# A change to a kernel

A Trainium2 kernel in raw Bass. Each change is traced through the code before it is run; then its result is given, and at the end why.

## The inputs

The reference program's inputs, by name, type and shape:

~~~text
x: float32 [64, 64, 128]
ctx_512: float32 [64, 64, 64]
itok_BxS2xS_0_7: int32 [64, 64, 64]
L0_attn_Wq: float32 [128, 128]
L0_attn_bq: float32 [128]
L0_attn_Wk: float32 [128, 128]
L0_attn_bk: float32 [128]
L0_attn_Wv: float32 [128, 128]
L0_attn_bv: float32 [128]
L0_attn_Wbeta: float32 [16, 128]
L0_attn_bbeta: float32 [16]
L0_attn_Wo: float32 [128, 128]
L0_attn_bo: float32 [128]
L0_attn_wq_conv: float32 [128, 4]
L0_attn_bq_conv: float32 [128]
L0_attn_wk_conv: float32 [128, 4]
L0_attn_bk_conv: float32 [128]
L0_attn_wv_conv: float32 [128, 4]
L0_attn_bv_conv: float32 [128]
L0_attn_norm_w: float32 [8]
L0_xattn_proj_in: float32 [8, 256, 128]
L0_xattn_proj_out: float32 [8, 128, 256]
L0_ffn_ln1_w: float32 [128]
L0_ffn_ln1_b: float32 [128]
L0_ffn_ln2_w: float32 [128]
L0_ffn_ln2_b: float32 [128]
L0_ffn_w_qkv: float32 [128, 384]
L0_ffn_b_qkv: float32 [384]
L0_ffn_w_o: float32 [128, 128]
L0_ffn_b_o: float32 [128]
L0_ffn_w_gate: float32 [128, 8]
L0_ffn_w1: float32 [8, 128, 512]
L0_ffn_b1: float32 [8, 512]
L0_ffn_w2: float32 [8, 512, 128]
L0_ffn_b2: float32 [8, 128]
~~~

## The kernel

This version passes the check below. Parts that the changes do not touch are left out, as marked.

~~~python
from contextlib import ExitStack
import concourse.bass as bass
from concourse import mybir
F32 = mybir.dt.float32
F32R = mybir.dt.float32r
I32 = mybir.dt.int32
ALU = mybir.AluOpType
ACT = mybir.ActivationFunctionType
AX = mybir.AxisListType
P = 128
B, S, D = 64, 64, 128
NTOK = B * S
H, HD = 16, 8
TAPS = 4
GT = 512
G = NTOK // GT
GB = GT // S
TILES = GT // P
PAD = S + TAPS - 1
CH = GT // B
NCH = S // CH
HC = CH // 2
XE, XH = 8, 256
XC = XH // P
XK = 64
NE, FH = 8, 512
FC = FH // P
# ... lines 28 to 39 left out
def free2(g):
    return g + 1
def free1(g):
    return g + 2
def dram_ap(t, offset, dims):
    return bass.AP(tensor=t.tensor, offset=offset, ap=[list(d) for d in dims])
def decoder_layer(nc, a, out, debug=None):
    with ExitStack() as whole:
        def keep(name, shape, dt=F32):
            return whole.enter_context(nc.sbuf_tensor(name, shape, dt))
        def sem(name):
            return whole.enter_context(nc.semaphore(name))
        w = {
            "ident": keep("ident", [P, P]),
            "headsel": keep("headsel", [P, H]),
            "halfpow": keep("halfpow", [P, TILES * H]),
            "wT": keep("wT", [P, 4, P]),
            "wbT": keep("wbT", [P, H, HD]),
            "pinT": keep("pinT", [P, XE * XC, P]),
            "poutT": keep("poutT", [P, XE * XC, P]),
            "cols": keep("cols", [P, NCOL]),
            "taps": keep("taps", [P, 3, TAPS]),
# ... lines 62 to 69 stand in the diff
        weights_stage(nc, a, w, sem)
        w["gates_stored"], w["all_gates"] = sem("gates_stored"), 2 * 16 * GATE_TURNS
        w["bT"] = keep("bT", [P, S, B])
        with ExitStack() as early:
            for name, shape in (("vT", [P, S, B]),
                                ("kT", [P, S, B]), ("qT", [P, S, B])):
                w[name] = early.enter_context(nc.sbuf_tensor(name, shape, F32))
            project_stage(nc, a, w, sem)
            for name in ("krep", "qrep"):
                w[name] = [early.enter_context(nc.sbuf_tensor(f"{name}{i}", [P, HD, CH, B], F32)) for i in range(2)]
# ... lines 80 to 83 left out
            w["picks_in"] = sem("picks_in")
            scale_stage(nc, a, w, scr, sem)
            delta_stage(nc, a, w, scr, sem)
        w["x1"] = keep("x1", [P, G * TILES, D])
        w["x1T"] = keep("x1T", [P, NTOK])
        mix_in_stage(nc, a, w, sem)
# ... lines 90 to 97 stand in the diff
        w["logits"] = keep("logits", [P, G * TILES, NE])
        w["w1"] = [w["pinT"], w["poutT"]]
        w["w2"] = w["bT"][:].rearrange("p t b -> p (t b)")
        w["experts_in"] = sem("experts_in")
        attend_stage(nc, a, w, sem)
        if debug == "h":
            return dump_tok(nc, w["x1"], out, sem)
# ... lines 105 to 112 left out
def dump(nc, t, out, sem):
    s = sem("dump")
    with nc.Block() as block:
        @block.sync
        def _(sp):
            dst = dram_ap(out, 0, [[NTOK, P], [1, NTOK]])
            sp.dma_start(dst, t[:].rearrange("p a b -> p (a b)")).then_inc(s, 16)
            sp.wait_ge(s, 16)
def weights_stage(nc, a, w, sem):
    raw_in, col_in, made, set_up, turned, moved_even, moved_odd, folded = (
        sem(n) for n in ("raw_in", "col_in", "made", "set_up", "turned", "moved_even", "moved_odd", "folded"))
    with ExitStack() as ctx:
        raw = ctx.enter_context(nc.sbuf_tensor("raw", [P, 4, D], F32))
        raw_b = ctx.enter_context(nc.sbuf_tensor("raw_b", [H, D], F32))
        raw_pin = ctx.enter_context(nc.sbuf_tensor("raw_pin", [P, XE * XC, D], F32))
        raw_pout = ctx.enter_context(nc.sbuf_tensor("raw_pout", [P, XE, XH], F32))
        NT = 4 + XE * XC * 2
        bank = [ctx.enter_context(nc.psum_tensor(f"turn{i}", [P, 4, P], F32)) for i in range(2)]
        bank_b = ctx.enter_context(nc.psum_tensor("turn_b", [P, H], F32))
# ... lines 132 to 143 left out
        def _(act):
            for i, n in enumerate(COLS):
                act.dma_start(cols[:, i:i + 1], dram_ap(a[n], 0, [[1, P], [1, 1]])).then_inc(col_in, 16)
            for i, n in enumerate(("L0_attn_wk_conv", "L0_attn_wq_conv", "L0_attn_wv_conv")):
                act.dma_start(taps[:, i, :], a[n]).then_inc(col_in, 16)
            act.dma_start(cols[:, C_BETA:C_BETA + 1],
                          dram_ap(a["L0_attn_bbeta"], 0, [[1, H], [0, HD], [1, 1]])).then_inc(col_in, 16)
            act.dma_start(cols[:, C_NORMW:C_NORMW + 1],
                          dram_ap(a["L0_attn_norm_w"], 0, [[0, H], [1, HD], [1, 1]])).then_inc(col_in, 16)
            act.dma_start(w["bo_row"][:], dram_ap(a["L0_attn_bo"], 0, [[0, P], [1, D]])).then_inc(col_in, 16)
            for i in range(3):
                act.dma_start(cols[:, C_QKV + i:C_QKV + i + 1],
                              dram_ap(a["L0_ffn_b_qkv"], i * D, [[1, P], [1, 1]])).then_inc(col_in, 16)
            act.wait_ge(turned, 1)
            nc.scalar.copy(w["wT"][:], bank[0][:]).then_inc(moved_even, 1)
            for b in range(2, NT // 4, 2):
                act.wait_ge(turned, b + 1)
                t = 4 * (b - 1)
                dst = w["pinT"] if t < XE * XC else w["poutT"]
                nc.scalar.copy(dst[:, t % (XE * XC):t % (XE * XC) + 4, :], bank[0][:]).then_inc(moved_even, 1)
        @block.gpsimd
        def _(pool):
            ident, headsel = w["ident"], w["headsel"]
            nc.gpsimd.memset(ident[:], 0.0).then_inc(made, 1)
# ... lines 168 to 170 left out
            nc.gpsimd.affine_select(out=ident[:], in_=ident[:], compare_op=ALU.not_equal, fill=1.0, base=0,
                                    pattern=[[-1, P]], channel_multiplier=1).then_inc(set_up, 1)
            nc.gpsimd.affine_select(out=headsel[:], in_=headsel[:], compare_op=ALU.is_ge, fill=0.0, base=0,
                                    pattern=[[-HD, H]], channel_multiplier=1).then_inc(made, 1)
            pool.wait_ge(made, 3)
            nc.gpsimd.affine_select(out=headsel[:], in_=headsel[:], compare_op=ALU.is_ge, fill=0.0, base=HD - 1,
                                    pattern=[[HD, H]], channel_multiplier=-1).then_inc(set_up, 1)
        @block.tensor
        def _(pe):
            pe.wait_ge(set_up, 3)
            pe.wait_ge(raw_in, 7 * 16)
            for b in range(NT // 4):
                if b >= 2:
                    pe.wait_ge(moved_odd if b % 2 else moved_even, b // 2)
                for i in range(4):
                    t = 4 * b + i - 4
                    if b == 0:
                        src = raw[:, i, :]
                    elif t < XE * XC:
                        src = raw_pin[:, t, :]
                    else:
                        t -= XE * XC
                        src = raw_pout[:, t // XC, (t % XC) * P:(t % XC + 1) * P]
                    last = nc.tensor.transpose(bank[b % 2][:, i, :], src, w["ident"][:])
                last.then_inc(turned, 1)
            nc.tensor.transpose(bank_b[:], raw_b[:], w["ident"][0:H, 0:H]).then_inc(turned, 1)
        @block.vector
        def _(dve):
            for b in range(1, NT // 4, 2):
                dve.wait_ge(turned, b + 1)
                t = 4 * (b - 1)
                dst = w["pinT"] if t < XE * XC else w["poutT"]
                nc.vector.tensor_copy(dst[:, t % (XE * XC):t % (XE * XC) + 4, :], bank[1][:]).then_inc(moved_odd, 1)
            dve.wait_ge(turned, NT // 4 + 1)
            nc.vector.tensor_copy(w["wbT"][:], bank_b[:].unsqueeze(2).to_broadcast([P, H, HD])).then_inc(set_up, 1)
            dve.wait_ge(col_in, 16 * (len(COLS) + 9))
            for i in range(3):
                nc.vector.scalar_tensor_tensor(out=cols[:, C_FOLD + i:C_FOLD + i + 1], in0=cols[:, i:i + 1],
                                               scalar=taps[:, i, TAPS - 1:TAPS], in1=cols[:, 3 + i:4 + i],
                                               op0=ALU.mult, op1=ALU.add).then_inc(folded, 1)
# ... lines 211 to 225 left out
def project_stage(nc, a, w, sem):
# ... lines 227 to 233 left out
    with ExitStack() as ctx:
        def mem(name, shape):
            return [ctx.enter_context(nc.sbuf_tensor(f"{name}{i}", shape, F32)) for i in range(2)]
# ... lines 237 to 241 left out
        ps_t = [ctx.enter_context(nc.psum_tensor(f"ps_t{i}", [P, GT], F32)) for i in range(2)]
# ... lines 243 to 265 left out
                    last = nc.tensor.transpose(ps_t[j][:, i * P:(i + 1) * P], xs[j][:, i, :], w["ident"][:])
# ... lines 267 to 282 left out
        def _(act):
# ... lines 284 to 286 left out
            def copy_x(x, j):
                act.wait_ge(x_turned, x + 1)
                nc.scalar.activation(xT[j][:], ps_t[j][:], ACT.Identity).then_inc(xT_ready, 1)
# ... lines 290 to 312 left out
        def _(dve):
# ... lines 314 to 317 left out
            def group(g, j):
                for t in range(TAPS - 1):
                    for i in range(3):
# ... lines 321 to 329 left out
                        nc.vector.scalar_tensor_tensor(out=dst, in0=pad[j][:, i, :, t:t + S],
                                                       scalar=taps[:, i, t:t + 1], in1=conv[j][:, i, :, :],
                                                       op0=ALU.mult, op1=ALU.add).then_inc(taps_done, 1)
# ... lines 333 to 338 left out
def scale_stage(nc, a, w, scr, sem):
    (squared, summed, rooted, beta_rooted, guarded, inverted, spread, turned, rb_ready, k_scaled, v_scaled, q_scaled) = (
        sem("sc_" + n) for n in (
            "squared", "summed", "rooted", "beta_rooted", "guarded", "inverted", "spread", "turned", "rb_ready",
            "k_scaled", "v_scaled", "q_scaled"))
    CW = CH * B
    NN = 2 * TILES * H
    with ExitStack() as ctx:
        def mem(name, shape):
            return [ctx.enter_context(nc.sbuf_tensor(f"sc_{name}{i}", shape, F32)) for i in range(2)]
# ... lines 349 to 359 left out
        def _(sp):
            for c in range(NCH):
                sp.wait_ge(k_scaled, c + 1)
                sp.dma_start(scr["k_scr"][:, c * CW:(c + 1) * CW], chunk(kT, c)).then_inc(w["stored"][c], 16)
                sp.wait_ge(q_scaled, c + 1)
                sp.dma_start(scr["q_scr"][:, c * CW:(c + 1) * CW], chunk(qT, c)).then_inc(w["stored"][c], 16)
# ... lines 366 to 369 left out
        def _(act):
            for t, name in ((w["pick_w"], "ctx_512"), (w["pick_e"], "itok_BxS2xS_0_7")):
                for b2 in range(2):
                    src = dram_ap(a[name], b2 * XK * S, [[S, XK], [2 * XK * S, B // 2], [1, S]])
                    act.dma_start(t[b2 * XK:(b2 + 1) * XK, :, :], src).then_inc(w["picks_in"], 16)
# ... lines 375 to 380 left out
            def group(c, j):
# ... lines 382 to 386 left out
                if not isinstance(c, int) or c >= 2:
                    act.wait_ge(turned, c - 1)
# ... lines 389 to 393 left out
        def _(pe):
# ... lines 395 to 404 left out
            def group(c, j):
# ... lines 406 to 416 left out
                last.then_inc(turned, 1)
# ... lines 418 to 429 left out
        def _(dve):
            def invert(x, j):
                dve.wait_ge(rooted, x + 1)
                nc.vector.tensor_scalar(norm[j][:], norm[j][:], NORM_EPS, None, ALU.add).then_inc(guarded, 1)
                dve.wait_ge(guarded, x + 1)
                nc.vector.reciprocal(norm[j][:], norm[j][:]).then_inc(inverted, 1)
            def scale(c, j):
                dve.wait_ge(beta_rooted, c + 1)
                dve.wait_ge(turned, c + 1)
                dve.wait_ge(v_scaled, free2(c))
# ... lines 440 to 449 left out
def load_replicated(sp, w, scr, column, cb):
    for t, name in ((w["krep"], "k_scr"), (w["qrep"], "q_scr")):
        for i in range(HD):
            src = dram_ap(scr[name], column + i * NTOK, [[HD * NTOK, H], [0, HD], [1, CH * B]])
            sp.dma_start(t[cb][:, i, :, :].rearrange("p t b -> p (t b)"), src).then_inc(w["kq_in"][cb], 16)
def delta_stage(nc, a, w, scr, sem):
    kq_in, krep, qrep = w["kq_in"], w["krep"], w["qrep"]
    gates_stored = w["gates_stored"]
# ... lines 458 to 467 left out
    with ExitStack() as ctx:
        def mem(name, shape, n=2, dt=F32):
            return [ctx.enter_context(nc.sbuf_tensor(f"{name}{i}", shape, dt)) for i in range(n)]
# ... lines 471 to 481 left out
        ps_o = [ctx.enter_context(nc.psum_tensor(f"ps_o{i}", [P, 512], F32)) for i in range(2)]
        ps_g = ctx.enter_context(nc.psum_tensor("ps_g", [2 * XE, GC], F32))
        oT = w["bT"]
# ... lines 485 to 495 left out
        def _(act):
            act.sem_inc(o_copied, CREDIT)
            act.wait_ge(const, 3 * XE + 1)
            act.wait_ge(picks_in, 64)
            def store_gates(turn):
                act.wait_ge(gated, turn * XE + (XE + CREDIT))
                if turn:
                    act.wait_ge(gates_stored, turn * 32)
                nc.scalar.activation(gates[:], ps_g[:], ACT.Identity).then_inc(gates_copied, 1)
                act.wait_ge(gates_copied, turn + 1)
                for b2 in range(2):
                    dst = dram_ap(scr["gate_scr"], turn * (2 * GC) + b2 * S, [[NTOK, XE], [2 * S, PT], [1, S]])
                    act.dma_start(dst, gates[b2 * XE:(b2 + 1) * XE, :].rearrange("e (n s) -> e n s", s=S)
                                  ).then_inc(gates_stored, 16)
            def copy_outputs(hc):
                act.wait_ge(o_summed, done(hc))
                nc.scalar.activation(oT[:, hc * HC:(hc + 1) * HC, :].rearrange("p t b -> p (t b)"),
                                     ps_o[hc % 2][:, 0:HC * B], ACT.Identity).then_inc(o_copied, 1)
            for n in range(NIT * XE):
# ... lines 515 to 518 left out
                act.wait_ge(gated, free2(n))
# ... lines 520 to 528 left out
        def _(pool):
# ... lines 530 to 532 left out
            pool.wait_ge(const, XE + 1)
            for e in range(XE):
                for b2 in range(2):
                    nc.gpsimd.memset(esel[b2 * XK:(b2 + 1) * XK, e, b2, e:e + 1], 1.0).then_inc(const, 1)
            pool.wait_ge(const, 3 * XE + 1)
            pool.sem_inc(qs_made, CREDIT * HC)
            for t in range(S):
                hc, c = t // HC, t // CH
                if t % HC == 0:
                    pool.wait_ge(o_summed, free2(hc))
# ... lines 543 to 555 left out
        def _(dve):
            nc.vector.memset(state[0][:], 0.0).then_inc(empty, 1)
            dve.wait_ge(empty, 1)
            for t in range(S):
# ... lines 560 to 582 left out
                for i, b in enumerate(halves):
                    dve.wait_ge(state_op, t * OPS + 7 + i)
                    nc.vector.tensor_tensor(new[:, :, b], old[:, :, b], rise[:, :, b], ALU.add).then_inc(state_op, 1)
        @block.tensor
        def _(pe):
            pe.sem_inc(o_summed, CREDIT)
            pe.sem_inc(gated, CREDIT)
            pe.wait_ge(const, 3 * XE + 1)
            with pe.Fori(0, NIT) as it:
                for hc in range(4):
                    n = it * 4 + hc
                    pe.wait_ge(qs_made, n * HC + (HC + CREDIT * HC))
                    pe.wait_ge(o_copied, free2(n))
                    for i in range(HD):
                        last = nc.tensor.matmul(ps_o[hc % 2][:, 0:HC * B], w["ident"][:],
                                                qs[hc % 2][:, i, :, :].rearrange("p t b -> p (t b)"),
                                                start=(i == 0), stop=(i == HD - 1))
                    last.then_inc(o_summed, 1)
                    for e in range(2 * hc, 2 * hc + 2):
                        pe.wait_ge(weighed, it * XE + (e + 1))
                        if e == 0:
                            pe.wait_ge(gates_copied, it)
                        nc.tensor.matmul(ps_g[:], esel[:, e, :, :].rearrange("p b e -> p (b e)"), wsel[e % 2][:],
                                         start=(e == 0), stop=(e == XE - 1)).then_inc(gated, 1)
# ... lines 607 to 610 left out
class LayerNorm:
    def __init__(self, nc, ctx, sem, w, name):
        self.nc, self.w = nc, w
        self.stats, self.mean, self.var, self.rstd = (
            [ctx.enter_context(nc.sbuf_tensor(f"{name}_{what}{i}", [P, TILES, n], F32)) for i in range(2)]
            for what, n in (("stats", 6), ("mean", 2), ("var", 1), ("rstd", 1)))
        self.stats_done, self.mean_done, self.var_done, self.rstd_done = w["ln_sems"]
        self.before = G * w["ln_stages"]
        w["ln_stages"] += 1
    def moments(self, dve, y, j, g):
        for n in range(TILES):
            last = self.nc.vector.bn_stats(self.stats[j][:, n, :], y[:, n, :])
        last.then_inc(self.stats_done, 1)
        dve.wait_ge(self.stats_done, g + (1 + self.before))
        carry_dve(self.nc, self.w)
        for n in range(TILES):
            last = self.nc.vector.bn_aggr(self.mean[j][:, n, :], self.stats[j][:, n, :])
        last.then_inc(self.mean_done, 1)
        dve.wait_ge(self.mean_done, g + (1 + self.before))
        self.nc.vector.tensor_scalar(self.var[j][:], self.mean[j][:, :, 1:2], LN_EPS, None, ALU.add
                                     ).then_inc(self.var_done, 1)
# ... lines 632 to 636 left out
    def normalise(self, dve, y, dst, j, g):
        dve.wait_ge(self.rstd_done, g + (1 + self.before))
        for n in range(TILES):
            last = self.nc.vector.tensor_scalar(dst[:, n, :], y[:, n, :], self.mean[j][:, n, 0:1],
                                                self.rstd[j][:, n, :], ALU.subtract, ALU.mult)
        return last
def group_tiles(t, g):
    return t[:, bass.ds(g * TILES, TILES), :]
def group_cols(t, g):
    return t[:, bass.ds(g * GT, GT)]
def mix_in_stage(nc, a, w, sem):
    x_in = [sem("mi_x_in0"), sem("mi_x_in1")]
    (squared, summed, rooted, inverted, spread, turned, normed, projected, biased, added, x1_ready, x1_turned, x1T_ready, x1_kept) = (
        sem("mi_" + n) for n in (
            "squared", "summed", "rooted", "inverted", "spread", "turned", "normed", "projected", "biased", "added", "x1_ready",
# ... lines 652 to 654 left out
    with ExitStack() as ctx:
        def mem(name, shape):
            return [ctx.enter_context(nc.sbuf_tensor(f"mi_{name}{i}", shape, F32)) for i in range(2)]
        def bank(name, shape):
            return [ctx.enter_context(nc.psum_tensor(f"mi_{name}{i}", shape, F32)) for i in range(2)]
        xs = mem("xs", [P, TILES, D])
        sq = mem("sq", [P, GB, S])
        rms = mem("rms", [P, TILES * H])
        rexp = mem("rexp", [P, TILES * H, HD])
        on = mem("on", [P, GB, S])
        y = mem("y", [P, TILES, D])
        x1 = mem("x1", [P, TILES, D])
        ps_s = bank("ps_s", [P, 512])
        ps_r, = [ctx.enter_context(nc.psum_tensor("mi_ps_r", [P, GB, S], F32))]
        ps_y = bank("ps_y", [P, TILES, D])
        ps_t, = [ctx.enter_context(nc.psum_tensor("mi_ps_t", [P, TILES, P], F32))]
        ln = LayerNorm(nc, ctx, sem, w, "mi_ln")
# ... lines 672 to 675 left out
        def _(sp):
            def load(g, j):
                sp.dma_start(xs[j][:], x[bass.ds(g * GT, GT), :].rearrange("(n p) d -> p n d", p=P)
                             ).then_inc(x_in[j], 16)
            load(0, 0)
            load(1, 1)
            with sp.Fori(0, G // 2 - 1) as it:
                for j in range(2):
# ... lines 684 to 689 stand in the diff
                if not isinstance(x, int) or x >= 2:
                    act.wait_ge(summed, x - 1)
                nc.scalar.activation(sq[j][:], cols_of(w["bT"], x), ACT.Square).then_inc(squared, 1)
            def root(x, j):
                act.wait_ge(summed, x + 1)
                nc.scalar.activation(rms[j][:], ps_s[j][:, 0:TILES * H], ACT.Sqrt, bias=cols[:, C_EPS:C_EPS + 1],
                                     scale=1.0 / HD).then_inc(rooted, 1)
            def repeat(x, j):
                act.wait_ge(inverted, x + 1)
                nc.scalar.activation(rexp[j][:], rms[j][:].unsqueeze(2).to_broadcast([P, TILES * H, HD]), ACT.Identity
                                     ).then_inc(spread, 1)
            def group(g, j):
# ... lines 702 to 707 left out
                nc.scalar.activation(group_cols(w["x1T"], g), ps_t[:].rearrange("p n d -> p (n d)"), ACT.Identity
# ... lines 709 to 721 left out
        def _(pe):
            def add_squares(x, j):
# ... lines 724 to 726 left out
                for n in range(TILES):
                    last = nc.tensor.matmul(ps_s[j][:, n * H:(n + 1) * H],
# ... lines 729 to 731 left out
            def turn_norms(x, j):
# ... lines 733 to 735 left out
                for n in range(TILES):
                    last = nc.tensor.transpose(ps_r[:].rearrange("p b s -> p (b s)")[:, n * P:(n + 1) * P],
                                               rexp[j][:, n * H:(n + 1) * H, :].rearrange("p h d -> p (h d)"),
                                               w["ident"][:])
                last.then_inc(turned, 1)
            def project(x, j):
                pe.wait_ge(normed, x + 1)
                if not isinstance(x, int) or x >= 2:
                    pe.wait_ge(added, x - 1)
# ... lines 745 to 748 left out
            def group(g, j):
# ... lines 750 to 757 left out
                for n in range(TILES):
                    last = nc.tensor.transpose(ps_t[:, n, :], x1[j][:, n, :], w["ident"][:])
# ... lines 760 to 771 left out
        def _(dve):
# ... lines 773 to 775 left out
            def scale(x, j):
                dve.wait_ge(turned, x + 1)
# ... lines 778 to 780 left out
            def group(g, j):
                dve.wait_ge(biased, g + 1)
                dve.wait_ge(projected, g + 1)
                nc.vector.tensor_tensor(y[j][:], xs[j][:], ps_y[j][:], ALU.add).then_inc(added, 1)
                dve.wait_ge(added, g + 1)
                ln.moments(dve, y[j], j, g)
# ... lines 787 to 790 left out
                dve.wait_ge(x1_turned, free2(g))
                dve.wait_ge(x1_kept, free2(g))
                ln.normalise(dve, y[j], x1[j], j, g).then_inc(x1_ready, 1)
# ... lines 794 to 802 left out
        def _(pool):
            def add_bias(x, j):
                pool.wait_ge(x_in[j], (x - j) * 8 + 16)
                nc.gpsimd.tensor_tensor(xs[j][:], xs[j][:], w["bo_row"][:].unsqueeze(1).to_broadcast([P, TILES, D]),
                                        ALU.add).then_inc(biased, 1)
            def group(g, j):
                if not final(g):
                    add_bias(g + 1, 1 - j)
                ln.root(pool, w["halfpow"], j, g)
                pool.wait_ge(x1_ready, g + 1)
                if not isinstance(g, int):
                    carry_pool(nc, w)
                nc.gpsimd.tensor_copy(group_tiles(w["x1"], g), x1[j][:]).then_inc(x1_kept, 1)
# ... lines 816 to 822 stand in the diff
    NS = 8
    LAG = 4
    COPY_AT, TURN_AT, ADD_AT, NORM_AT = 5, 7, 9, 13
    NEXT_AT = 8
    BY_DVE = 1
    (hidden, relued, used, high, low_pool, low_dve, x_high, x_split, w_high, pin_split, pout_split, sum_copied,
     turned, added, x2_ready, stats_done) = (sem("xa_" + n) for n in (
         "hidden", "relued", "used", "high", "low_pool", "low_dve", "x_high", "x_split", "w_high", "pin_split",
         "pout_split", "sum_copied", "turned", "added", "x2_ready", "stats_done"))
    with ExitStack() as ctx:
        def mem(name, shape, n=2, dt=F32):
            return [ctx.enter_context(nc.sbuf_tensor(f"xa_{name}{i}", shape, dt)) for i in range(n)]
        def bank(name, shape, n):
            return [ctx.enter_context(nc.psum_tensor(f"xa_{name}{i}", shape, F32)) for i in range(n)]
        gates = mem("gates", [P, XE, GT])
        hid = mem("hid", [P, GT], NB)
# ... lines 839 to 846 stand in the diff
        ln = LayerNorm(nc, ctx, sem, w, "xa_ln")
        block = ctx.enter_context(nc.Block())
        def wait(eng, semaphore, value):
            if not isinstance(value, int) or value > 0:
                eng.wait_ge(semaphore, value)
        def wait_low(eng, g, m):
            if m % NB == BY_DVE:
                wait(eng, low_dve, g * (NJ // NB) + (m // NB + 1))
            else:
# ... lines 856 to 867 stand in the diff
                    load(it * 2 + (j + 2), j)
        @block.tensor
        def _(pe):
            def product(out, weights, m, operand, start, stop):
                (w_hi, w_lo), (o_hi, o_lo) = weights, operand
                nc.tensor.matmul(out, w_hi[:, m, :], o_hi, start=start, stop=False)
                nc.tensor.matmul(out, w_hi[:, m, :], o_lo, start=False, stop=False)
                return nc.tensor.matmul(out, w_lo[:, m, :], o_hi, start=False, stop=stop)
            def turn(x, j):
                pe.wait_ge(sum_copied, x + 1)
# ... lines 878 to 884 stand in the diff
                    pe.wait_ge(pout_split, m // 4 + 1)
                wait_low(pe, g, m)
                if m == 0 and (not isinstance(g, int) or g >= 2):
                    pe.wait_ge(sum_copied, g - 1)
                product(ps_o[j][:], (pout_hi, pout_lo), m, (hid_hi[m % NS][:], hid_lo[m % NS][:]),
                        m == 0, m == NJ - 1).then_inc(used, 1)
# ... lines 891 to 904 left out
            pe.sem_inc(turned, CREDIT)
# ... lines 906 to 909 left out
        @block.scalar
        def _(act):
            def split_x(x, j):
                if not isinstance(x, int) or x >= 2:
                    act.wait_ge(hidden, (x - 1) * NJ)
# ... lines 915 to 922 stand in the diff
                    wait(act, used, g * NJ + (m + 1 - NS))
                    nc.scalar.activation(hid_hi[m % NS][:], hid[m % NB][:], ACT.Identity).then_inc(high, 1)
                    if m == COPY_AT and not first(g):
                        copy_sum(g - 1, 1 - j)
                    if m == NEXT_AT and not final(g):
                        split_x(g + 1, 1 - j)
            split_x(0, 0)
            for b in range(NJ // 4):
                for hi, src in ((pin_hi, w["pinT"]), (pout_hi, w["poutT"])):
                    nc.scalar.activation(hi[:, 4 * b:4 * b + 4, :], src[:, 4 * b:4 * b + 4, :], ACT.Identity
                                         ).then_inc(w_high, 1)
            all_groups(act, group)
            copy_sum(G - 1, 1)
        @block.vector
# ... lines 937 to 947 stand in the diff
                for n in range(TILES):
                    t = bass.ds(x * TILES + n, 1)
                    last = nc.vector.bn_stats(w["stats"][:, t, :].rearrange("p n s -> p (n s)"),
                                              w["x2"][:, t, :].rearrange("p n d -> p (n d)"))
                last.then_inc(stats_done, 1)
            def group(g, j):
                dve.wait_ge(gates_in[j], (g - j) * 8 + 16)
                for m in range(NJ):
# ... lines 956 to 964 left out
                    if m == ADD_AT and not first(g):
                        add(g - 1, 1 - j)
                    if m == NORM_AT and not first(g):
                        normalise(g - 1, 1 - j)
# ... lines 969 to 974 left out
            add(G - 1, 1)
            normalise(G - 1, 1)
        @block.gpsimd
        def _(pool):
# ... lines 979 to 984 left out
            def group(g, j):
                for m in range(NJ):
# ... lines 987 to 990 left out
                    if m == ADD_AT + 1 and not first(g):
                        ln.root(pool, w["halfpow"], 1 - j, g - 1)
# ... lines 993 to 1001 left out
            ln.root(pool, w["halfpow"], 1, G - 1)
def attend_stage(nc, a, w, sem):
    UB = 2
    NU = GB // UB
    RG = 4
    NPR = GB // 2
# ... lines 1008 to 1014 stand in the diff
         sem("at_" + n) for n in (
             "moments", "rooted", "xh_ready", "xh_turned", "h1_ready", "twin_ready", "q_proj", "q_read", "k_proj",
             "k_read", "v_proj", "v_read", "scored", "maxed", "shifted", "exped", "p_turned", "p_copied", "mixed",
             "inverted", "c_ready", "c_turned", "c_copied", "o_proj", "x2_biased", "h_ready", "summed", "hh_ready",
             "hh_turned", "h2_ready", "routed", "logits_ready", "h2_kept", "const", "mask_made"))
    cols = w["cols"]
    with ExitStack() as ctx:
        def mem(name, shape, n=2):
# ... lines 1023 to 1033 stand in the diff
        dev, = mem("dev", [P, NT], 1)
        rstd, = mem("rstd", [P, NT, 1], 1)
        xh = mem("xh", [P, TILES, D])
        h1T, = mem("h1T", [P, GB, 2, S], 1)
        qx = mem("qx", [P, GB, RG, S])
        kx = mem("kx", [P, GB, RG, S])
        vx = mem("vx", [P, GB * 2, 2, 2, 2, HD + 1])
# ... lines 1041 to 1044 left out
        cx = mem("cx", [P, GB * 8, HD])
        cT, = mem("cT", [P, NPR, 2, 2, S], 1)
        xb = mem("xb", [P, TILES, D])
        h = mem("h", [P, TILES, D])
        hh = mem("hh", [P, TILES, D])
        h2T = mem("h2T", [P, GT])
# ... lines 1051 to 1053 left out
        ps_m, = bank("ps_m", [P, 512], 1)
        mix = ps_c[:, 0:UB * 16 * (HD + 1)].rearrange("p (n x y h d) -> p n x y h d", x=2, y=2, h=2, d=HD + 1)
        mix_slots = ps_c[:, 0:UB * 16 * (HD + 1)].rearrange("p (n h d) -> p n h d", h=2, d=HD + 1)
        ln2 = LayerNorm(nc, ctx, sem, w, "at_ln2")
        tiles_m = ps_m[:].rearrange("p (n d) -> p n d", n=TILES)
        batches_m = ps_m[:].rearrange("p (b s) -> p b s", b=GB)
# ... lines 1060 to 1080 stand in the diff
            for t in (*vx, *kx, cT):
                nc.gpsimd.memset(t[:], 0.0).then_inc(const, 1)
            pool.wait_ge(const, 5)
            for j in range(2):
                for half in range(2):
                    nc.gpsimd.memset(vx[j][half * S:(half + 1) * S, :, half, :, :, HD:HD + 1], 1.0).then_inc(const, 1)
            pool.wait_ge(const, 9)
            pool.wait_ge(weights_in, NW * 16)
            def output(x, j):
# ... lines 1090 to 1093 left out
                nc.gpsimd.tensor_tensor(group_tiles(w["x1"], x), h[j][:], group_tiles(w["x2"], x), ALU.add
# ... lines 1095 to 1104 left out
            def group(g, j):
                if not final(g):
                    twin(g + 1)
                if not isinstance(g, int) or g >= 2:
                    pool.wait_ge(h_ready, free2(g))
                    carry_pool(nc, w, 2)
                nc.gpsimd.tensor_tensor(xb[j][:], group_tiles(w["x2"], g),
                                        bo[:].unsqueeze(1).to_broadcast([P, TILES, D]), ALU.add).then_inc(x2_biased, 1)
# ... lines 1113 to 1120 left out
        def _(pe):
            pe.wait_ge(weights_in, NW * 16)
            pe.wait_ge(const, 9)
            pe.wait_ge(mask_made, 5)
            def turn_x(x, j):
# ... lines 1126 to 1129 left out
                for n in range(TILES):
                    last = nc.tensor.transpose(tiles_m[:, n, :], xh[j][:, n, :], w["ident"][:])
                last.then_inc(xh_turned, 1)
            def make_q(x):
                pe.wait_ge(h1_ready, x + 1)
                nc.tensor.matmul(ps_m[:], wqkv[:, 0, :], h1T[:, :, 0, :], start=True, stop=True).then_inc(q_proj, 1)
            def make_k(x):
                pe.wait_ge(q_read, x + 1)
                nc.tensor.matmul(ps_m[:], wqkv[:, 1, :], h1T[:, :, 0, :], start=True, stop=True).then_inc(k_proj, 1)
            def make_v(x, half):
                if half == 0:
# ... lines 1141 to 1144 left out
                for b in range(4):
                    last = nc.tensor.matmul(tiles_m[:, b, :], h1T[:, half * 4 + b, :, :].rearrange("p a s -> p (a s)"),
                                            wqkv[:, 2, :], start=True, stop=True)
# ... lines 1148 to 1158 left out
            def turn_probs(n, u, b):
                pe.wait_ge(p_copied, n * UB + (b + 1))
                for rp in range(2):
                    for hp in range(2):
                        last = nc.tensor.transpose(
                            ps_p[b][:, rp * 2 + hp, :],
                            prob[u][:, b * 2 + hp, 2 * rp:2 * rp + 2, :].rearrange("p r s -> p (r s)"), w["ident"][:])
# ... lines 1166 to 1175 left out
            def turn_mix(x, j, after_v):
# ... lines 1177 to 1181 left out
                for p in range(NPR):
                    last = nc.tensor.transpose(tiles_m[:, p, :], cx[j][:, p * 16:p * 16 + 16, :].rearrange("p n d -> p (n d)"),
                                               w["ident"][:])
# ... lines 1185 to 1195 left out
                    last = nc.tensor.transpose(tiles_m[:, n, :], hh[j][:, n, :], w["ident"][:])
# ... lines 1197 to 1253 left out
        def _(act):
            act.sem_inc(p_copied, CREDIT)
            act.sem_inc(logits_ready, CREDIT)
            act.wait_ge(moments, 2)
            nc.scalar.activation(dev[:], var[:], ACT.Sqrt).then_inc(rooted, 1)
            act.sem_inc(h2_ready, CREDIT)
            act.wait_ge(weights_in, NW * 16)
            act.wait_ge(const, 9)
            def read_h1(x):
                act.wait_ge(xh_turned, x + 1)
                nc.scalar.activation(h1T[:, :, 0, :], batches_m, ACT.Identity, bias=cols[:, C_LN1B:C_LN1B + 1],
                                     scale=cols[:, C_LN1W:C_LN1W + 1]).then_inc(h1_ready, 1)
            def read_k(x, j):
                act.wait_ge(k_proj, x + 1)
                for r in range(RG):
                    rows = slice(32 * r, 32 * r + 32)
                    last = nc.scalar.activation(kx[j][rows, :, r, :], batches_m[rows], ACT.Identity,
                                                bias=cols[rows, C_QKV + 1:C_QKV + 2])
                last.then_inc(k_read, 1)
            def read_v(x, j, half):
                act.wait_ge(v_proj, x * 2 + (half + 1))
                for r2 in range(2):
                    rows = slice(r2 * S, (r2 + 1) * S)
                    src = ps_m[rows, :].rearrange("p (n x y d) -> p n x y d", x=2, y=4, d=HD)[:, :, r2, :, :]
                    dst = vx[j][rows, half * GB:(half + 1) * GB, r2, :, :, 0:HD].rearrange("p n y h d -> p n (y h) d")
                    last = nc.scalar.activation(dst, src, ACT.Identity)
                last.then_inc(v_read, 1)
            def copy_turned(n, b):
                act.wait_ge(p_turned, n * UB + (b + 1))
                nc.scalar.activation(pT[b][:], ps_p[b][:], ACT.Identity).then_inc(p_copied, 1)
# ... lines 1284 to 1287 left out
            def read_mix(x):
                act.wait_ge(c_turned, x + 1)
                src = ps_m[:].rearrange("p (n h s) -> p n h s", n=NPR, h=2)
                for b2 in range(2):
                    rows = slice(b2 * 64, (b2 + 1) * 64)
                    for half in range(2):
                        last = nc.scalar.activation(cT[rows, :, half, b2, :], src[rows, :, half, :], ACT.Identity,
                                                    bias=bv[rows, half:half + 1])
                last.then_inc(c_copied, 1)
            def read_h2(x, j):
                act.wait_ge(hh_turned, x + 1)
                act.wait_ge(h2_kept, free2(x))
                nc.scalar.activation(h2T[j][:], ps_m[:], ACT.Identity, bias=cols[:, C_LN2B:C_LN2B + 1],
                                     scale=cols[:, C_LN2W:C_LN2W + 1]).then_inc(h2_ready, 1)
            def read_logits(x):
                act.wait_ge(routed, x + 1)
                nc.scalar.activation(group_tiles(w["logits"], x),
                                     ps_m[:, 0:TILES * NE].rearrange("p (n e) -> p n e", e=NE), ACT.Identity
# ... lines 1306 to 1339 left out
        def _(dve):
            for h4 in range(RG):
                nc.vector.tensor_reduce(qmask[:, h4:h4 + 1], w["headsel"][:, h4:H:RG], AX.X, ALU.add).then_inc(mask_made, 1)
            for t in range(NT):
                last = nc.vector.bn_aggr(mean[:, t, :], w["stats"][:, t, :])
            last.then_inc(moments, 1)
            dve.wait_ge(moments, 1)
            nc.vector.tensor_scalar(var[:], mean[:, :, 1], LN_EPS, None, ALU.add).then_inc(moments, 1)
# ... lines 1348 to 1354 stand in the diff
            nc.vector.reciprocal(r, dev[:]).then_inc(moments, 1)
            dve.wait_ge(moments, 3)
            nc.vector.tensor_tensor(dev[:], r, r, ALU.mult).then_inc(moments, 1)
            dve.wait_ge(moments, 4)
            nc.vector.tensor_tensor(dev[:], dev[:], var[:], ALU.mult).then_inc(moments, 1)
            dve.wait_ge(moments, 5)
            nc.vector.tensor_scalar(dev[:], dev[:], -0.5, 1.5, ALU.mult, ALU.add).then_inc(moments, 1)
            dve.wait_ge(moments, 6)
            nc.vector.tensor_tensor(r, r, dev[:], ALU.mult).then_inc(moments, 1)
            dve.wait_ge(moments, 7)
            def normalise_x(x, j):
                if not isinstance(x, int) or x >= 2:
                    dve.wait_ge(xh_turned, x - 1)
                for n in range(TILES):
                    t = bass.ds(x * TILES + n, 1)
                    last = nc.vector.tensor_scalar(xh[j][:, n, :], w["x2"][:, t, :].rearrange("p n d -> p (n d)"),
# ... lines 1371 to 1373 left out
            def read_q(x, j):
                dve.wait_ge(q_proj, x + 1)
                for h4 in range(RG):
                    last = nc.vector.tensor_scalar(qx[j][:, :, h4, :], batches_m, cols[:, C_QKV:C_QKV + 1],
                                                   qmask[:, h4:h4 + 1], ALU.add, ALU.mult)
# ... lines 1379 to 1387 left out
            def divide(n, j, u):
                dve.wait_ge(mixed, n * UB + UB)
                for half in range(2):
                    rows = slice(half * S, (half + 1) * S)
                    last = nc.vector.reciprocal(rden[u % 2][rows, :], mix_slots[rows, :, half, HD])
                last.then_inc(inverted, 1)
                dve.wait_ge(inverted, n + 1)
                for half in range(2):
                    rows = slice(half * S, (half + 1) * S)
                    last = nc.vector.tensor_tensor(cx[j][rows, u * 16:u * 16 + 16, :], mix_slots[rows, :, half, 0:HD],
                                                   rden[u % 2][rows, :].unsqueeze(2).to_broadcast([S, UB * 8, HD]),
                                                   ALU.mult)
                last.then_inc(c_ready, 1)
            def residual(x, j):
                dve.wait_ge(x2_biased, x + 1)
                dve.wait_ge(summed, free2(x))
                dve.wait_ge(o_proj, x + 1)
                nc.vector.tensor_tensor(h[j][:], xb[j][:], tiles_m, ALU.add).then_inc(h_ready, 1)
                dve.wait_ge(h_ready, done(x))
                ln2.moments(dve, h[j], j, x)
            def normalise_h(x, j):
                ln2.normalise(dve, h[j], hh[j], j, x).then_inc(hh_ready, 1)
# ... lines 1410 to 1435 left out
def moe_stage(nc, a, w, out, sem):
    NJ = NE * FC
    HB = 4
    GB_ = 2 * FC
    NT = NTOK // P
# ... lines 1441 to 1447 left out
    with ExitStack() as ctx:
        def mem(name, shape, n=2):
            return [ctx.enter_context(nc.sbuf_tensor(f"mo_{name}{i}", shape, F32)) for i in range(n)]
        def bank(name, shape, n):
            return [ctx.enter_context(nc.psum_tensor(f"mo_{name}{i}", shape, F32)) for i in range(n)]
        b1_rows, = mem("b1_rows", [NJ, P], 1)
        b1, = mem("b1", [P, NE, FC], 1)
        b2, = mem("b2", [NE, D], 1)
        def part(name, shape):
            return ctx.enter_context(nc.sbuf_tensor(f"mo_{name}", shape, F32R))
# ... lines 1458 to 1473 left out
        ln = LayerNorm(nc, ctx, sem, w, "mo_ln")
# ... lines 1475 to 1477 left out
        def _(sp):
            sp.dma_start(b1_rows[:], a["L0_ffn_b1"].rearrange("e (c p) -> (e c) p", p=P)).then_inc(b_in, 16)
            sp.dma_start(b2[:], a["L0_ffn_b2"]).then_inc(b_in, 16)
# ... lines 1481 to 1489 left out
        def _(pool):
            for e in range(NE):
                nc.gpsimd.memset(rank[:, e:e + 1], float(NE - e)).then_inc(ranked, 1)
# ... lines 1493 to 1505 left out
            def split_w1(e):
                src = w["w1"][e // 4][:, e % 4 * FC:(e % 4 + 1) * FC, :]
                hi, lo = (t[:, e * FC:(e + 1) * FC, :] for t in (w1_hi, w1_lo))
                nc.gpsimd.tensor_copy(hi, src).then_inc(w1_split, 1)
                pool.wait_ge(w1_split, 2 * e + 1)
                nc.gpsimd.tensor_tensor(lo, src, hi.bitcast(F32), ALU.subtract).then_inc(w1_split, 1)
# ... lines 1512 to 1523 left out
        def _(pe):
# ... lines 1525 to 1527 left out
            nc.tensor.transpose(ps_w_all[:, 0:NJ], b1_rows[:], w["ident"][0:NJ, 0:NJ]).then_inc(b1_turned, 1)
            with pe.Fori(0, G // 2) as it:
                for j in range(2):
# ... lines 1531 to 1541 left out
                    def down(e):
                        pe.wait_ge(gelued, g * NJ + (e * FC + FC + HB))
                        pe.wait_ge(combined, g * NE + (e + 1))
# ... lines 1545 to 1555 left out
                        last = nc.tensor.transpose(ps_w[:, n * P:(n + 1) * P], we[j][:, n, :], w["ident"][:])
# ... lines 1557 to 1560 left out
                    pe.wait_ge(combined, g * NE + 2)
# ... lines 1562 to 1570 left out
        def _(act):
# ... lines 1572 to 1578 left out
            with act.Fori(0, G // 2) as it:
                for j in range(2):
                    g = it * 2 + j
                    for e in range(NE):
                        act.wait_ge(used, g * NE + (e + 1))
# ... lines 1584 to 1592 left out
        def _(dve):
# ... lines 1594 to 1603 left out
            dve.wait_ge(ranked, NE)
# ... lines 1605 to 1619 left out
            with dve.Fori(0, G // 2) as it:
                for j in range(2):
                    g = it * 2 + j
                    dve.wait_ge(we_turned, free2(g))
                    nc.vector.tensor_copy(we[j][:], group_tiles(share, g)).then_inc(we_copied, 1)
                    dve.wait_ge(we_copied, g + 1)
                    dve.wait_ge(biased, g + 1)
                    nc.vector.tensor_tensor(acc[j][:], group_tiles(w["x1"], g), ps_b[:], ALU.add).then_inc(share_ready, 1)
                    for e in range(NE):
                        dve.wait_ge(used, g * NE + (e + 3))
                        if e == 0:
                            dve.wait_ge(share_ready, g + 1)
                        else:
                            dve.wait_ge(combined, g * NE + (e + 2))
# ... lines 1634 to 1638 left out
                    dve.wait_ge(combined, g * NE + (NE + 2))
                    ln.moments(dve, acc[j], j, g)
                    dve.wait_ge(stored[j], it * 16 + 16)
                    ln.normalise(dve, acc[j], fin[j], j, g).then_inc(o_ready, 1)
# ... lines 1643 to 1660 left out
~~~

## The check

Each version is built for the chip and then run in the instruction-level simulator with its race detector on. The run must end, and the outputs must be finite and agree with the reference within bounds. A version can fail by a data race, a semaphore race, a deadlock, NaN or inf, wrong values, a read of memory that it has not written, or a refusal by the build. The simulator fills memory that was never written with NaN and refuses most reads of bytes that still belong to an earlier tile. The race detector takes semaphore waits and drains, with what follows from them, as order. Queue order serves between TensorE's matmuls and transposes, except in the row-tile case below; on another engine it does not order a compute instruction's write after an earlier compute instruction's read, whatever the distance. It also counts as data races, when nothing orders them, two engines on one PSUM bank and 32-partition quadrant, reads included; two matmuls from different row tiles of one tiling mode into one bank and quadrant; and two Pool instructions in which different Q7 cores both read or both write the same 16 partitions, the cores being counted from each operand's start partition. A wait on an engine's compute instruction covers its earlier compute instructions. Most reads of SBUF or PSUM bytes last written under another tensor's name are refused, padding included.

## Change 1, to the kernel above

~~~diff
--- before.py
+++ after.py
@@ -62,8 +62,7 @@
             "bo_row": keep("bo_row", [P, D]),
         }
         scr = {n: nc.dram_tensor(n, shape, F32, kind="Internal").ap()
-               for n, shape in (("k_scr", [P, NTOK]), ("q_scr", [P, NTOK]), ("gate_scr", [XE, NTOK]),
-                                ("x1_scr", [P, NTOK]), ("x2_scr", [P, NTOK]))}
+               for n, shape in (("k_scr", [P, NTOK]), ("q_scr", [P, NTOK]), ("gate_scr", [XE, NTOK]))}
         w["idle_dve"], w["idle_pool"] = keep("idle_dve", [P, 1]), keep("idle_pool", [P, 4])
         w["ln_sems"] = [sem(f"ln_{what}") for what in ("stats_done", "mean_done", "var_done", "rstd_done")]
         w["ln_stages"] = 0
@@ -90,8 +89,12 @@
         if debug == "x1":
             return dump_tok(nc, w["x1"], out, sem)
         w["x2"] = keep("x2", [P, G * TILES, D])
+        for name, shape in (("wqkv", [P, 3, D]), ("wg", [P, NE]), ("bo", [P, D]),
+                            ("bv", [P, 2]), ("wo", [P, 2, D])):
+            w[name] = keep(name, shape)
+        w["attend_in"] = sem("attend_in")
         w["stats"] = keep("stats", [P, G * TILES, 6])
-        xattn_stage(nc, w, scr, sem)
+        xattn_stage(nc, a, w, scr, sem)
         if debug == "x2":
             return dump_tok(nc, w["x2"], out, sem)
         w["h2T"] = w["x1T"]
@@ -684,6 +687,7 @@
                     g = it * 2 + j
                     sp.wait_ge(added, g + 1)
                     load(g + 2, j)
+            sp.wait_ge(w["gates_stored"], w["all_gates"])
         @block.scalar
         def _(act):
             def squares(x, j):
@@ -816,7 +820,7 @@
             pool.sem_inc(x1_kept, CREDIT)
             add_bias(0, 0)
             all_groups(pool, group)
-def xattn_stage(nc, w, scr, sem):
+def xattn_stage(nc, a, w, scr, sem):
     gates_in = [sem("xa_gates_in0"), sem("xa_gates_in1")]
     NJ = XE * XC
     NB = 4
@@ -839,8 +843,8 @@
         hid_hi, hid_lo = mem("hid_hi", [P, GT], NS, F32R), mem("hid_lo", [P, GT], NS, F32R)
         x_hi, x_lo = mem("x_hi", [P, GT], 2, F32R), mem("x_lo", [P, GT], 2, F32R)
         (pin_hi, pin_lo), (pout_hi, pout_lo) = (mem(n, [P, NJ, P], 2, F32R) for n in ("pin", "pout"))
-        oT = mem("oT", [P, GT])
-        y = mem("y", [P, TILES, D])
+        oT, = mem("oT", [P, GT], 1)
+        y, = mem("y", [P, TILES, D], 1)
         ps_h = bank("ps_h", [P, GT], NB)
         ps_o = bank("ps_o", [P, GT], 2)
         ps_t, = bank("ps_t", [P, TILES, D], 1)
@@ -856,12 +860,20 @@
                 wait(eng, low_pool, g * (NJ - NJ // NB) + (m // NB * (NB - 1) + (m % NB + 1 if m % NB < BY_DVE else m % NB)))
         @block.sync
         def _(sp):
-            sp.wait_ge(w["gates_stored"], w["all_gates"])
             def load(g, j):
                 src = dram_ap(scr["gate_scr"], g * GT, [[0, P], [NTOK, XE], [1, GT]])
                 sp.dma_start(gates[j][:], src).then_inc(gates_in[j], 16)
             load(0, 0)
             load(1, 1)
+            sp.dma_start(w["wqkv"][:].rearrange("p a d -> p (a d)"), a["L0_ffn_w_qkv"]).then_inc(w["attend_in"], 16)
+            for half in range(2):
+                for b2 in range(2):
+                    src = dram_ap(a["L0_ffn_w_o"], half * HD * D, [[2 * HD * D, H // 2], [D, HD], [1, D]])
+                    sp.dma_start(w["wo"][b2 * 64:(b2 + 1) * 64, half, :], src).then_inc(w["attend_in"], 16)
+                    src = dram_ap(a["L0_ffn_b_qkv"], 2 * D + half * HD, [[2 * HD, H // 2], [1, HD], [1, 1]])
+                    sp.dma_start(w["bv"][b2 * 64:(b2 + 1) * 64, half:half + 1], src).then_inc(w["attend_in"], 16)
+            sp.dma_start(w["wg"][:], a["L0_ffn_w_gate"]).then_inc(w["attend_in"], 16)
+            sp.dma_start(w["bo"][:], dram_ap(a["L0_ffn_b_o"], 0, [[0, P], [1, D]])).then_inc(w["attend_in"], 16)
             with sp.Fori(0, G // 2 - 1) as it:
                 for j in range(2):
                     sp.wait_ge(relued, it * (2 * NJ) + (j + 1) * NJ)
@@ -878,7 +890,7 @@
                 if not first(x):
                     pe.wait_ge(added, x)
                 for n in range(TILES):
-                    last = nc.tensor.transpose(ps_t[:, n, :], oT[j][:, n * P:(n + 1) * P], w["ident"][:])
+                    last = nc.tensor.transpose(ps_t[:, n, :], oT[:, n * P:(n + 1) * P], w["ident"][:])
                 last.then_inc(turned, 1)
             def out_part(g, j, m):
                 if first(g) and m % 4 == 0:
@@ -915,8 +927,8 @@
                 nc.scalar.activation(x_hi[j][:], group_cols(w["x1T"], x), ACT.Identity).then_inc(x_high, 1)
             def copy_sum(x, j):
                 act.wait_ge(used, x * NJ + NJ)
-                act.wait_ge(turned, free2(x))
-                nc.scalar.activation(oT[j][:], ps_o[j][:], ACT.Identity).then_inc(sum_copied, 1)
+                act.wait_ge(turned, free1(x))
+                nc.scalar.activation(oT[:], ps_o[j][:], ACT.Identity).then_inc(sum_copied, 1)
             def group(g, j):
                 for m in range(NJ):
                     act.wait_ge(relued, g * NJ + (m + 1))
@@ -937,11 +949,11 @@
         def _(dve):
             def add(x, j):
                 dve.wait_ge(turned, done(x))
-                nc.vector.tensor_tensor(y[j][:], group_tiles(w["x1"], x), ps_t[:], ALU.add).then_inc(added, 1)
+                nc.vector.tensor_tensor(y[:], group_tiles(w["x1"], x), ps_t[:], ALU.add).then_inc(added, 1)
                 dve.wait_ge(added, x + 1)
-                ln.moments(dve, y[j], j, x)
+                ln.moments(dve, y, j, x)
             def normalise(x, j):
-                ln.normalise(dve, y[j], group_tiles(w["x2"], x), j, x).then_inc(x2_ready, 1)
+                ln.normalise(dve, y, group_tiles(w["x2"], x), j, x).then_inc(x2_ready, 1)
                 dve.wait_ge(x2_ready, x + 1)
                 if not isinstance(x, int):
                     carry_dve(nc, w)
@@ -1008,7 +1020,7 @@
     AHEAD = 2
     NW = 11
     NT = NTOK // P
-    weights_in = sem("at_weights_in")
+    weights_in = w["attend_in"]
     (moments, rooted, xh_ready, xh_turned, h1_ready, twin_ready, q_proj, q_read, k_proj, k_read, v_proj, v_read,
      scored, maxed, shifted, exped, p_turned, p_copied, mixed, inverted, c_ready, c_turned, c_copied, o_proj,
      x2_biased, h_ready, summed, hh_ready, hh_turned, h2_ready, routed, logits_ready, h2_kept, const, mask_made) = (
@@ -1023,11 +1035,7 @@
             return [ctx.enter_context(nc.sbuf_tensor(f"at_{name}{i}", shape, F32)) for i in range(n)]
         def bank(name, shape, n):
             return [ctx.enter_context(nc.psum_tensor(f"at_{name}{i}", shape, F32)) for i in range(n)]
-        wqkv, = mem("wqkv", [P, 3, D], 1)
-        wo, = mem("wo", [P, 2, D], 1)
-        wg, = mem("wg", [P, NE], 1)
-        bo, = mem("bo", [P, D], 1)
-        bv, = mem("bv", [P, 2], 1)
+        wqkv, wo, wg, bo, bv = (w[n] for n in ("wqkv", "wo", "wg", "bo", "bv"))
         qmask, = mem("qmask", [P, RG], 1)
         mean, = mem("mean", [P, NT, 2], 1)
         var, = mem("var", [P, NT], 1)
@@ -1060,21 +1068,11 @@
         block = ctx.enter_context(nc.Block())
         @block.sync
         def _(sp):
-            sp.dma_start(wqkv[:].rearrange("p a d -> p (a d)"), a["L0_ffn_w_qkv"]).then_inc(weights_in, 16)
-            for half in range(2):
-                for b2 in range(2):
-                    src = dram_ap(a["L0_ffn_w_o"], half * HD * D, [[2 * HD * D, H // 2], [D, HD], [1, D]])
-                    sp.dma_start(wo[b2 * 64:(b2 + 1) * 64, half, :], src).then_inc(weights_in, 16)
-                    src = dram_ap(a["L0_ffn_b_qkv"], 2 * D + half * HD, [[2 * HD, H // 2], [1, HD], [1, 1]])
-                    sp.dma_start(bv[b2 * 64:(b2 + 1) * 64, half:half + 1], src).then_inc(weights_in, 16)
-            sp.dma_start(wg[:], a["L0_ffn_w_gate"]).then_inc(weights_in, 16)
-            sp.dma_start(bo[:], dram_ap(a["L0_ffn_b_o"], 0, [[0, P], [1, D]])).then_inc(weights_in, 16)
             for e in range(NE):
                 sp.dma_start(w["w1"][e // 4][:, e % 4 * FC:(e % 4 + 1) * FC, :].rearrange("p c f -> p (c f)"),
                              a["L0_ffn_w1"][e]).then_inc(w["experts_in"], 16)
                 sp.dma_start(w["w2"][:, e * FC * D:(e + 1) * FC * D].rearrange("p (c d) -> p c d", d=D),
                              a["L0_ffn_w2"][e].rearrange("(c p) d -> p c d", p=P)).then_inc(w["experts_in"], 16)
-            sp.wait_ge(weights_in, NW * 16)
             sp.wait_ge(w["experts_in"], NE * 32)
         @block.gpsimd
         def _(pool):
@@ -1348,7 +1346,6 @@
             dve.wait_ge(mask_made, 4)
             nc.vector.tensor_scalar(qmask[:], qmask[:], float(HD) ** -0.5, None, ALU.mult).then_inc(mask_made, 1)
             dve.wait_ge(mask_made, 5)
-            dve.wait_ge(weights_in, NW * 16)
             dve.sem_inc(h_ready, CREDIT)
             dve.wait_ge(rooted, 1)
             r = rstd[:].rearrange("p n o -> p (n o)")
~~~

### Trace

1. Hunks in order.
 - `scr` loses `x1_scr` and `x2_scr`.
 - New `keep` tensors `wqkv`, `wg`, `bo`, `bv`, `wo`, and the semaphore `attend_in`; `xattn_stage` gains `a`.
 - Mix-in's sync body ends with `sp.wait_ge(w["gates_stored"], w["all_gates"])`.
 - In `xattn_stage`, `oT` and `y` go from two buffers to one. The `gates_stored` wait goes, and the weight DMAs come in after `load(1, 1)`.
 - `turn` reads `oT[:, ...]`; `copy_sum` waits `free1(x)` on `turned`.
 - `add`, `moments` and `normalise` use the single `y`.
 - In `attend_stage`, `weights_in = w["attend_in"]`, the five tensors come from `w`, the sync body loses the loads and its wait, and the DVE loses its wait.

2. Do the removed DRAM names have users? No printed line reads `scr["x1_scr"]` or `scr["x2_scr"]`; dumps take `out`, and the gate path uses `gate_scr`. The left-out lines cannot be checked; the printed stages pass x1 and x2 through SBUF.

3. Space in cross-attention, per partition: `wqkv` 1536, `wg` 32, `bo` 512, `bv` 8, `wo` 1024, together 3112 B. One `oT` and one `y` go away, 2048 B each. Net: 984 B less. In attend the same five tensors existed as `at_` tensors, so its total stays. In the MoE stage 3112 B is new. The named keeps there come to about 86 KiB (x1, x1T, x2 and bT at 16 KiB each, pinT and poutT at 8 KiB each, the rest small), and two split expert arrays, `w1_hi` and `w1_lo`, would add about 32 KiB. The other MoE buffers are left out, so the total cannot be formed, but the known part is far from 208 KiB.

4. Semaphore count: `at_weights_in` goes, `attend_in` comes. Both live to the end through `whole`, so there is no growth.

5. Count on `attend_in`: `wqkv` 1, `wo` 2*2 = 4, `bv` 4, `wg` 1, `bo` 1, so 11 DMAs at 16 = 176. `NW = 11` and the waits are `NW * 16` = 176, the full sum. Several DMAs share the semaphore, but no wait asks for an intermediate value, so the Trainium skill's page "DMA: Bandwidth & Descriptors" warning about partial fills does not bite.

6. Who reads the five tensors, and behind which wait? PE (`wqkv` in `make_q`) is behind its `pe.wait_ge(weights_in, NW * 16)`; ACT (`bv` in `read_mix`) behind its own wait; Pool (`bo` in `group`) behind `pool.wait_ge(weights_in, NW * 16)`. The DVE wait is gone. DVE's printed operands, among them `cols`, `qmask`, `stats`, `x2`, `xb`, PSUM and `rden`, include none of the five. `cols[:, C_QKV...]` is loaded in `weights_stage` on `col_in`. Its results that depend on weights arrive through `q_proj`, `x2_biased`, `o_proj`. Nothing printed is exposed. The sync wait's removal leaves three engines that wait for all 176.

7. Could the early weight DMAs overwrite live bytes? They sit right after `x2`, on bytes mix-in used for `on`, `y` or `x1` copies. Mix-in's block ends before the cross-attention block begins; its input DMAs were all awaited through `x_in` by `add_bias`. The SP gate loads wrote 32 KiB across about this same range from the same queue position, with the same dependence on the block boundary. The tensors themselves are kept, so cross-attention's and attend's scratch do not overlay them while the DMAs are in flight across the boundary. The operands are the same DRAM patterns and slices as before, under the new names.

8. The gates wait. Does `load(0, 0)` of `gate_scr` still follow the stores? SP in mix-in waits for `2 * 16 * GATE_TURNS`, two 16-counts per `store_gates`. Then SP itself, later in program order, issues the load. All stores were issued by ACT in delta, so the wait in mix-in ends; nothing in mix-in is needed to raise it. A side effect is that the stores' SBUF source is done before any cross-attention engine writes, which is stricter than before.

9. `oT` single: who orders ACT's new write after PE's read? The numbers: `free2(g) = g + 1` and `free1(g) = g + 2` fit a credit of 2 (two buffers: g-2 finished gives g-1 plus 2). PE does `pe.sem_inc(turned, CREDIT)`.
 - x=0: `copy_sum(0)` waits turned >= 2, met by the credit. PE `turn(0)` waits sum_copied >= 1 and raises turned to 3.
 - x=1: waits turned >= 3, so `turn(0)` is complete before `oT` is rewritten.
 - x=4: waits 6, four turns done, that is 0..3.
 - x=7 (G = 8): waits 9, turns 0..6 done.
 The reader side is `pe.wait_ge(sum_copied, x + 1)`. The increment is on the last transpose, and a wait covers earlier ones.

10. Does that tighter wait make a cycle? ACT reaches `copy_sum(x)` at m=5 of group x+1. The `turn(x-1)` it needs stands at TURN_AT 7 of PE's group x, and that waits for sum_copied x (ACT, group x, m=5) and added x-1 (DVE, `add(x-2)` at m=9 of group x-1). Each edge points back to an earlier group. With x=1: ACT group 2 m=5 needs PE group 1 step 7, which needs ACT group 1 m=5. ACT has passed that. At the end, `copy_sum(7)` needs `turn(6)`, in PE group 7. No cycle.

11. `y` single. On the DVE a write is not ordered after an earlier read by queue order. Order of calls: `add(x)` at m=9 of group x+1, `normalise(x)` at m=13 of the same group, `add(x+1)` at m=9 of group x+2. So the value of `y` lives from 9 to 13 with no overlap. At the tail: `normalise(6)` at m=13 of group 7, then `add(7)`, `normalise(7)`.

12. The write in `add(x+1)` against the reads in `normalise(x)`: those reads end with `.then_inc(x2_ready, 1)` and then `dve.wait_ge(x2_ready, x + 1)`, before anything else on that queue. For x=0 it waits 1, for x=6 it waits 7. A wait on the last instruction covers the TILES instructions before it and the earlier `bn_stats` reads. The read of `y` after its write follows `dve.wait_ge(added, x + 1)`. Pool's `ln.root` is called with `halfpow`, not `y`. Left-out lines of this block cannot be checked for other uses.

13. PSUM: `ps_t` is still guarded by `added`, `ps_o` by `sum_copied`; one `oT` does not weaken either. Shapes match: `oT` [P, GT] takes `ps_o[j]` [P, GT]; `y` [P, TILES, D] takes `ps_t`. `mem(..., 1)` is unpacked with a trailing comma, so both are tensors, and `moments` slices `y[:, n, :]` as before.

14. Weighing: no fault was found. The riskiest new access is the rewrite of the single `y` in `add(x+1)`, which `dve.wait_ge(x2_ready, x + 1)` closes; next is `oT`, closed by `act.wait_ge(turned, free1(x))`. What remains is unseen lines and the unformed MoE space total. The forecast is a pass.

Verdict before the run: it passes the check (chance of passing: 91 in 100).

### Result

The version passed the check.

## Why change 1 passed

A near version failed with a data race:

~~~text
RaceCondition: Single-core race (core 0)
WRITE(xa_pout1) without proper synchronization with prior op READ(gates0) that updates gates_stored to 112, but this WRITE only waited on gates_stored >= 96. The prior op is SDMA packets on HWDGE queue of Activation (qActDynamicHW) engines 0,1,2,3,4,5,6,7 (#29 on engine 0).
Prior Instruction I-1331 : ACT DMACopy wait:S[de_gates_copied]>=4 out=[dt.float32@gate_scr_set+3072:[[4096, 8], [128, 8], [1, 64]]] in=[dt.float32@gates0_set:[[512, 8], [64, 8], [1, 64]]] queue=qActDynamicHW mode=Copy oob_is_err=True cce_op=AluOpType.bypass single_packet=False ant_dge_precooked=True  update:S[gates_stored]+=16
[cut]
~~~

From that version to this one:

~~~diff
--- before.py
+++ after.py
@@ -688,4 +688,5 @@
                     sp.wait_ge(added, g + 1)
                     load(g + 2, j)
+            sp.wait_ge(w["gates_stored"], w["all_gates"])
         @block.scalar
         def _(act):
@@ -860,5 +861,4 @@
         @block.sync
         def _(sp):
-            sp.wait_ge(w["gates_stored"], w["all_gates"])
             def load(g, j):
                 src = dram_ap(scr["gate_scr"], g * GT, [[0, P], [NTOK, XE], [1, GT]])
~~~

The riskiest place is the moved wait on the gate stores. In the delta stage ACT's DMAs read `gates` in SBUF, and that stage's printed lines hold no wait for the last ones. The message names one: `gates_copied` >= 4 and offset 3072 mean turn 3 with `b2` = 0, which raises `gates_stored` to 112. The 96 is ACT's own `turn * 32` for turn 3.

In the near version only SP waited for `all_gates`, inside the cross-attention block. Its wait does not hold back the write of `xa_pout1`, so that write could reach those bytes while the DMA still read them. Here `sp.wait_ge(w["gates_stored"], w["all_gates"])` ends mix-in's SP body, so the block's end holds every engine back. SP's later `load` of `gate_scr` stays ordered too.

The kernel before the change also had the wait only in cross-attention. The five new `keep` tensors, 3112 B allocated ahead of the `xa_` tensors, likely moved `xa_pout1` onto the old `gates0` bytes; addresses are not printed, and the old layout with this wait is not otherwise run.

The deciding rule comes from the message: a read by a DMA must be known complete before a compute instruction rewrites its bytes. The skill page on DMA gives the completion semaphore as that order.

On a chip. No chip run of this version is shown, and a pass in the simulator leaves that open.

The trace in hindsight. The forecast was right. Step 8 decided it: it saw that the stores' "SBUF source is done before any cross-attention engine writes". It called this a side effect, and step 14 then named the single `y` as the riskiest access.

Step 12, "covers the TILES instructions before it": TILES is 4, so three `tensor_scalar` instructions precede the last. Step 3, "come to about 86 KiB": the tensors whose shapes are printed sum to about 88.7 KiB; the pass settles that space suffices.

Step 7 guessed at the bytes under the new tensors ("`on`, `y` or `x1` copies"). Step 10, "Each edge points back to an earlier group": the edge from `turn(x-1)` to ACT's `copy_sum(x-1)` stays within group x, from step 7 to m=5; it points to an earlier step, so there is still no cycle. Steps 2, 6, 10 and 12 leaned partly on left-out lines; the pass closes those doubts for the simulator. The counts 176 and 3112 B, and the `turned` values of step 9, hold on recount.

To carry over. When new long-lived SBUF tensors shift later scratch, check every DMA of an earlier stage that still reads its SBUF source. For a DMA on ACT's or SP's queue, like these stores, a completion wait that covers it must stand before the block boundary that all engines cross, or every engine that rewrites the bytes must be ordered behind that wait; on one queue inside the next block it does not by itself hold the other engines.
